# A change to a kernel

A Trainium2 kernel in Tile for eight cores. Each change is traced through the code before it is run; then its result is given, and at the end why.

## The inputs

From the reference program:

~~~python
kernel_name = 'mk_decoder_preln_d1_seqx_r4_4f6002'
~~~

The reference program's inputs, by name, type and shape, before any split over the cores:

~~~text
x: bfloat16 [4, 512, 256]
ctx_1024: bfloat16 [4, 64, 256]
L0_attn_Wq: bfloat16 [256, 256]
L0_attn_bq: bfloat16 [256]
L0_attn_Wk: bfloat16 [256, 256]
L0_attn_bk: bfloat16 [256]
L0_attn_Wv: bfloat16 [256, 256]
L0_attn_bv: bfloat16 [256]
L0_attn_Wo: bfloat16 [256, 256]
L0_attn_bo: bfloat16 [256]
L0_xattn_Wq: bfloat16 [256, 256]
L0_xattn_bq: bfloat16 [256]
L0_xattn_Wk: bfloat16 [256, 256]
L0_xattn_bk: bfloat16 [256]
L0_xattn_Wv: bfloat16 [256, 256]
L0_xattn_bv: bfloat16 [256]
L0_xattn_Wo: bfloat16 [256, 256]
L0_xattn_bo: bfloat16 [256]
L0_ffn_gate_w: bfloat16 [256, 32]
L0_ffn_shared_gate_w: bfloat16 [256, 512]
L0_ffn_shared_up_w: bfloat16 [256, 512]
L0_ffn_shared_down_w: bfloat16 [512, 256]
L0_ffn_routed_gate_w: bfloat16 [32, 256, 512]
L0_ffn_routed_up_w: bfloat16 [32, 256, 512]
L0_ffn_routed_down_w: bfloat16 [32, 512, 256]
~~~

## The kernel

This version passes the check below.

~~~python
import numpy as np
from concourse import bass, mybir
from concourse.kernels.custom_comms.mesh import tile_mesh_allgather_device
bf = mybir.dt.bfloat16
f16 = mybir.dt.float16
f32 = mybir.dt.float32
i32 = mybir.dt.int32
u32 = mybir.dt.uint32
ALU = mybir.AluOpType
ACT = mybir.ActivationFunctionType
AX = mybir.AxisListType
GROUPS = [list(range(8))]
BIG = 20000.0
CAP = 128
def input_shard_spec():
    return {
        "x": (("core_a", "core_b"), None, None),
        "ctx_1024": (("core_a", "core_b"), None, None),
    }
def _tables():
    p = np.arange(128)
    h = np.zeros((128, 348), np.float16)
    e = np.arange(32)
    h[:, 316:348] = 1024 * (e % 4) + 128 * (e // 4)
    h[:, 0:128] = np.eye(128)
    h[:, 128:160] = np.arange(32)
    h[:, 160:168] = np.arange(8)[None, :] * 128 + p[:, None]
    h[112:, 185] = BIG
    h[:, 188:316] = np.arange(1, 129)
    koh = np.zeros((16, 512), np.float16)
    blkind = np.zeros((128, 4, 128), np.float16)
    for kt in range(4):
        row = 8 * (kt // 2) + p // 16
        koh[row, kt * 128 + p] = 1
        blkind[p, kt, row] = 1
    koh[0] = 1
    q = np.arange(256)
    blkq = 8 * (q // 128) + (q % 128) // 16
    pen = (-BIG * (np.arange(16)[:, None] > blkq[None, :])).astype(np.float16)
    g = np.zeros((128, 128 + 512 + 256 + 8), np.float16)
    g[:, 0:128] = p[:, None] < p[None, :]
    g[:, 128:640] = blkind.reshape(128, 512)
    g[:16, 640:896] = pen < 0
    g[:, 896:904] = p[:, None] // 16 == np.arange(8)[None, :]
    core = np.zeros((8, 128, 9), np.float32)
    core[:, :, 0:8] = np.arange(8)[None, :] <= np.arange(8)[:, None, None]
    core[:, :, 8] = 4.0 * np.arange(8)[:, None]
    sel = np.zeros((16, 8, 128), np.float16)
    for i in range(16):
        sel[i, i // 2, 64 * (i % 2):64 * (i % 2) + 64] = 1
    return {"sel": sel, "first": h, "second": g, "koh": koh, "pen": pen, "core": core}
def kernel(tc, ins, outs):
    nc = tc.nc
    V, S, G, PE, SP = nc.vector, nc.scalar, nc.gpsimd, nc.tensor, nc.sync
    out = outs[0]
    T = {k: nc.inline_tensor(v, name="tb_" + k) for k, v in _tables().items()}
    with (
        tc.sbuf_pool(name="cst", bufs=1) as cp,
        tc.sbuf_pool(name="wk", bufs=2) as wk,
        tc.psum_pool(name="ps", bufs=3) as pp,
    ):
        def bank(tag, dt=f32):
            bufs = {"a": 2, "b": 2, "c": 2, "o0": 1, "o1": 1}[tag]
            n = 512 if dt == f32 else 1024
            return pp.tile([128, n], dt, name="bk" + tag, tag=tag, bufs=bufs)
        def load(name, shape, dt, src, eng=None):
            tl = cp.tile(shape, dt, name=name)
            (eng or SP).dma_start(out=tl[:], in_=src)
            return tl
        S.preload_act_table_set("exp_and_others")
        warm = cp.tile([128, 512], f16, name="warm")
        V.memset(warm[:], 0.0)
        wps = bank("b")
        for i in range(9):
            PE.matmul(wps[:], lhsT=warm[:, 0:128], rhs=warm[:], start=True, stop=True)
        X = cp.tile([128, 2, 2, 256], bf, name="X")
        xv = ins["x"][0].rearrange("(t p two) d -> p t two d", t=2, two=2)
        W = {}
        def load_w(a, m, eng):
            W[a, m] = load(f"w_{a}{m}", [128, 2, 256], bf, ins[f"L0_{a}_{m}"].rearrange("(c p) i -> p c i", p=128), eng)
        SP.dma_start(out=X[:, 0], in_=xv[:, 0])
        first = load("first", [128, 348], f16, T["first"][:], S)
        base32 = first[:, 316:348]
        SP.dma_start(out=X[:, 1], in_=xv[:, 1])
        load_w("attn", "Wk", S)
        load_w("attn", "Wq", SP)
        load_w("attn", "Wv", S)
        ident16 = first[:, 0:128]
        iota32 = first[:, 128:160]
        tokid = first[:, 160:168]
        negz = first[:, 184:186]
        iota128 = first[:, 188:316]
        ident32 = cp.tile([128, 128], f32, name="ident32")
        V.tensor_copy(ident32[:], ident16)
        identb = cp.tile([128, 128], bf, name="identb")
        G.tensor_copy(identb[:], ident16)
        bcol = {}
        for a in ("attn", "xattn"):
            for m in ("bk", "bq", "bv"):
                tb = cp.tile([128, 2], bf, name=f"bb_{a}{m}")
                G.dma_start(out=tb[:], in_=ins[f"L0_{a}_{m}"].rearrange("(c p) -> p c", p=128))
                tl = cp.tile([128, 2], f32, name=f"b_{a}{m}")
                G.tensor_scalar_mul(tl[:], tb[:], 0.25 if m == "bq" else 1.0)
                bcol[a, m] = tl
        brow = {}
        for a in ("attn", "xattn"):
            tl = cp.tile([128, 256], bf, name=f"bo_{a}")
            G.dma_start(out=tl[:], in_=ins[f"L0_{a}_bo"][:].partition_broadcast(128))
            brow[a] = tl
        Qp = cp.tile([128, 2, 8, 256], f16, name="Qp")
        Kst = cp.tile([128, 8, 512], f16, name="Kst")
        V.memset(Qp[64:128, 0], 0.0)
        G.memset(Qp[0:64, 1], 0.0)
        for e in range(2):
            SP.dma_start(out=Qp[64 * e:64 * e + 16, e], in_=T["pen"][:].unsqueeze(1).broadcast_to((16, 8, 256)))
            SP.dma_start(out=Kst[64 * e:64 * e + 16], in_=T["koh"][:].unsqueeze(1).broadcast_to((16, 8, 512)))
        sel = cp.tile([128, 8, 128], f16, name="sel")
        G.memset(sel[:], 0.0)
        SP.dma_start(out=sel[0:16], in_=T["sel"][:])
        nmt = cp.tile([128, 2, 128], f16, name="nmt")
        G.memset(nmt[:], 0.0)
        NM = cp.tile([128, 2, 8, 128], f16, name="NM")
        G.memset(NM[:], 0.0)
        negz32 = cp.tile([128, 2], f32, name="negz32")
        G.tensor_copy(negz32[:], negz)
        def stats(src):
            n = len(src)
            st = wk.tile([128, n, 6], f32, name=f"st{n}", bufs=4)
            mv = wk.tile([128, n, 2], f32, name=f"mv{n}", bufs=4)
            for t in range(n):
                V.bn_stats(st[:, t, :], src[t])
                V.bn_aggr(mv[:, t, :], st[:, t, :])
            yield mv
            ve = wk.tile([128, n], f32, name=f"ve{n}", bufs=4)
            V.tensor_scalar(ve[:], mv[:, :, 1], 1e-5, 256.0, ALU.add, ALU.mult)
            y = wk.tile([128, n], f32, name=f"ry{n}", bufs=4)
            V.tensor_scalar(y[:].bitcast(i32), ve[:].bitcast(i32), -0.5, 1597463007.0, ALU.mult, ALU.add)
            a = wk.tile([128, n], f32, name=f"ra{n}", bufs=4)
            for c in (3.0, 12.0):
                if n == 1:
                    V.scalar_tensor_tensor(a[:], y[:], ve[:], y[:], ALU.mult, ALU.mult)
                else:
                    V.tensor_tensor(a[:], y[:], ve[:], ALU.mult)
                    V.tensor_tensor(a[:], a[:], y[:], ALU.mult)
                V.scalar_tensor_tensor(y[:], a[:], -c, y[:], ALU.add, ALU.mult)
            return mv, y
        def layernorm(src, h):
            mv, r = yield from stats(src)
            for t in range(len(src)):
                V.tensor_scalar(h[:, t, :], src[t], mv[:, t, 0:1], r[:, t:t + 1], ALU.subtract, ALU.mult)
            return mv, r
        def weight_t(a, m, scale=1.0):
            wt = cp.tile([128, 2, 256], bf, name=f"wt_{a}{m}")
            ps = bank("b", bf)
            for ic in range(2):
                for oc in range(2):
                    PE.transpose(ps[:, ic * 256 + oc * 128: ic * 256 + oc * 128 + 128], W[a, m][:, oc, ic * 128:(ic + 1) * 128], identb[:])
            S.activation(wt[:].rearrange("p c o -> p (c o)"), ps[:, 0:512], ACT.Copy, scale=scale)
            return wt
        WkT = weight_t("attn", "Wk")
        WqT = weight_t("attn", "Wq", 0.25)
        WvT = weight_t("attn", "Wv")
        hT = [cp.tile([128, 2, 2, 2, 128], f16, name=f"h1T{z}") for z in range(2)]
        for t in range(2):
            h1 = wk.tile([128, 2, 256], f32, name="h1")
            for _ in layernorm([X[:, t, 0], X[:, t, 1]], h1):
                pass
            ps = bank("a")
            for ic in range(2):
                for two in range(2):
                    PE.transpose(ps[:, (2 * ic + two) * 128:(2 * ic + two + 1) * 128], h1[:, two, ic * 128:(ic + 1) * 128], ident32[:])
            p4 = ps[:].rearrange("p (c w q) -> p c (w q)", c=2, w=2)
            S.activation(hT[0][:, :, t].rearrange("p c w q -> p c (w q)"), p4, ACT.Copy)
            V.tensor_tensor(hT[1][:, :, t].rearrange("p c w q -> p c (w q)"), p4, hT[0][:, :, t].rearrange("p c w q -> p c (w q)"), ALU.subtract)
        par = PE.partition_id() % 2
        kd = nc.dram_tensor("kd", [2, 128, 3, 512], f16)
        qd = nc.dram_tensor("qd", [2, 128, 3, 256], f16)
        khl = cp.tile([128, 2, 3, 512], f16, name="khl")
        qhl = cp.tile([128, 2, 3, 256], f16, name="qhl")
        for oc in range(2):
            psk = bank("b")
            for t in range(2):
                n = 0
                for ic in range(2):
                    for hl in range(2):
                        PE.matmul(psk[:, t * 256:(t + 1) * 256], lhsT=WkT[:, ic, oc * 128:(oc + 1) * 128], rhs=hT[hl][:, ic, t].rearrange("p w q -> p (w q)"), start=n == 0, stop=n == 3)
                        n += 1
            psq = bank("a")
            n = 0
            for ic in range(2):
                for hl in range(2):
                    PE.matmul(psq[:, 0:256], lhsT=WqT[:, ic, oc * 128:(oc + 1) * 128], rhs=hT[hl][:, ic, :, bass.ds(par, 1), :].rearrange("p t o q -> p t (o q)"), start=n == 0, stop=n == 3)
                    n += 1
            S.activation(khl[:, oc, 0], psk[:], ACT.Identity, bias=bcol["attn", "bk"][:, oc:oc + 1])
            S.activation(qhl[:, oc, 1], psq[:, 0:256], ACT.Identity, bias=bcol["attn", "bq"][:, oc:oc + 1])
            V.scalar_tensor_tensor(khl[:, oc, 1], psk[:], bcol["attn", "bk"][:, oc:oc + 1], khl[:, oc, 0], ALU.add, ALU.subtract)
            V.tensor_copy(khl[:, oc, 2], khl[:, oc, 0])
            V.scalar_tensor_tensor(qhl[:, oc, 0], psq[:, 0:256], bcol["attn", "bq"][:, oc:oc + 1], qhl[:, oc, 1], ALU.add, ALU.subtract)
            V.tensor_copy(qhl[:, oc, 2], qhl[:, oc, 1])
            SP.dma_start(out=kd[oc], in_=khl[:, oc])
            SP.dma_start(out=qd[oc], in_=qhl[:, oc])
        for oc in range(2):
            for e in range(2):
                SP.dma_start(out=Kst[64 * e + 16:64 * e + 64, 4 * oc:4 * oc + 4], in_=kd[oc].rearrange("(i e d) r f -> e (d r) i f", e=2, d=16)[e])
            for e in range(2):
                SP.dma_start(out=Qp[64 * e + 16:64 * e + 64, e, 4 * oc:4 * oc + 4], in_=qd[oc].rearrange("(i e d) r f -> e (d r) i f", e=2, d=16)[e])
        pid = SP.partition_id()
        Xo = cp.tile([128, 2, 1, 256], bf, name="Xo")
        SP.dma_start(out=Xo[:], in_=xv[:, :, bass.ds(pid % 2, 1), :])
        second = load("second", [128, 904], f16, T["second"][:])
        tri16 = second[:, 0:128]
        blkind = second[:, 128:640].rearrange("p (k b) -> p k b", k=4)
        cmask = second[:, 640:896]
        hmask = second[:, 896:904]
        load_w("attn", "Wo", SP)
        load_w("xattn", "Wk", SP)
        load_w("xattn", "Wv", SP)
        ctxs = load("ctxs", [64, 256], bf, ins["ctx_1024"][0])
        load_w("xattn", "Wq", SP)
        load_w("xattn", "Wo", SP)
        gatew = load("gatew", [128, 2, 32], bf, ins["L0_ffn_gate_w"].rearrange("(c p) e -> p c e", p=128))
        core = load("core", [128, 9], f32, T["core"][bass.ds(pid, 1)].rearrange("o p t -> (o p) t"))
        rle = core[:, 0:8]
        c4 = core[:, 8:9]
        sg = load("sg", [128, 2, 512], bf, ins["L0_ffn_shared_gate_w"].rearrange("(c p) e -> p c e", p=128))
        su = load("su", [128, 2, 512], bf, ins["L0_ffn_shared_up_w"].rearrange("(c p) e -> p c e", p=128))
        sd = load("sd", [128, 4, 256], bf, ins["L0_ffn_shared_down_w"].rearrange("(c p) e -> p c e", p=128))
        rg = load("rg", [128, 4, 2, 512], bf, ins["L0_ffn_routed_gate_w"][bass.ds(pid * 4, 4)].rearrange("e (c p) i -> p e c i", p=128))
        ru = load("ru", [128, 4, 2, 512], bf, ins["L0_ffn_routed_up_w"][bass.ds(pid * 4, 4)].rearrange("e (c p) i -> p e c i", p=128))
        rd = load("rd", [128, 4, 4, 256], bf, ins["L0_ffn_routed_down_w"][bass.ds(pid * 4, 4)].rearrange("e (c p) i -> p e c i", p=128))
        Va = cp.tile([128, 4, 16, 17], f16, name="Va")
        G.memset(Va[:, :, :, 16:17], 1.0)
        for t in range(2):
            psv = bank("a")
            for two in range(2):
                n = 0
                for ic in range(2):
                    for hl in range(2):
                        PE.matmul(psv[:, two * 256:(two + 1) * 256], lhsT=hT[hl][:, ic, t, two, :], rhs=WvT[:, ic, :], start=n == 0, stop=n == 3)
                        n += 1
            V.tensor_copy(Va[:, 2 * t:2 * t + 2, :, 0:16], psv[:].rearrange("p (t h d) -> p t h d", t=2, h=16))
        psb = bank("a")
        for kt in range(4):
            PE.matmul(psb[:, 0:272], lhsT=blkind[:, kt, :], rhs=Va[:, kt].rearrange("p h d -> p (h d)"), start=kt == 0, stop=kt == 3)
        Vb = cp.tile([128, 272], f16, name="Vb")
        S.activation(Vb[:], psb[:, 0:272], ACT.Copy)
        SV = cp.tile([128, 2, 272], f32, name="SV")
        for t in range(2):
            pss = bank("a")
            PE.matmul(pss[:, 0:272], lhsT=cmask[:, t * 128:(t + 1) * 128], rhs=Vb[:], start=True, stop=True)
            S.activation(SV[:, t, :], pss[:, 0:272], ACT.Copy)
        def out_const(a, wt):
            bvb = cp.tile([128, 2, 128], bf, name="bvb" + a)
            for ic in range(2):
                G.tensor_scalar(bvb[:, ic, :], ones16[:], bcol[a, "bv"][:, ic:ic + 1], None, ALU.mult)
            ps = bank("c")
            for ic in range(2):
                PE.matmul(ps[:, 0:256], lhsT=bvb[:, ic, :], rhs=wt[:, ic, :], start=ic == 0, stop=ic == 1)
            r = cp.tile([128, 256], f32, name="oc" + a)
            V.tensor_tensor(r[:], ps[:, 0:256], brow[a][:], ALU.add)
            return r
        ones16 = cp.tile([128, 128], f16, name="ones16")
        G.memset(ones16[:], 1.0)
        WoT = weight_t("attn", "Wo")
        XkT = weight_t("xattn", "Wk")
        XvT = weight_t("xattn", "Wv")
        XqT = weight_t("xattn", "Wq", 0.25)
        XoT = weight_t("xattn", "Wo")
        oc1 = out_const("attn", WoT)
        oc2 = out_const("xattn", XoT)
        xb = cp.tile([128, 2, 256], f32, name="xb")
        for t in range(2):
            G.tensor_tensor(xb[:, t], Xo[:, t, 0], oc1[:], ALU.add)
        cT = cp.tile([128, 2, 2, 64], bf, name="cT")
        psc = bank("b", bf)
        for ic in range(2):
            PE.transpose(psc[:, ic * 64:ic * 64 + 64], ctxs[:, ic * 128:(ic + 1) * 128], identb[0:64, 0:64])
        for r in range(2):
            V.tensor_copy(cT[:, :, r, :], psc[:, 0:128].rearrange("p (c k) -> p c k", c=2))
        psk = bank("b")
        for oc in range(2):
            for ic in range(2):
                PE.matmul(psk[:, oc * 64:oc * 64 + 64], lhsT=XkT[:, ic, oc * 128:(oc + 1) * 128], rhs=cT[:, ic, 0, :], start=ic == 0, stop=ic == 1)
        k2s = cp.tile([128, 2, 2, 64], f16, name="k2s")
        K2 = cp.tile([128, 2, 2, 8, 64], f16, name="K2")
        for oc in range(2):
            S.activation(k2s[:, 0, oc], psk[:, oc * 64:oc * 64 + 64], ACT.Identity, bias=bcol["xattn", "bk"][:, oc:oc + 1])
            V.scalar_tensor_tensor(k2s[:, 1, oc], psk[:, oc * 64:oc * 64 + 64], bcol["xattn", "bk"][:, oc:oc + 1], k2s[:, 0, oc], ALU.add, ALU.subtract)
            for hl in range(2):
                G.tensor_tensor(K2[:, hl, oc], k2s[:, hl, oc].unsqueeze(1).broadcast_to((128, 8, 64)), hmask.unsqueeze(2).broadcast_to((128, 8, 64)), ALU.mult)
        V2 = cp.tile([128, 8, 2, 17], f16, name="V2")
        G.memset(V2[:], 0.0)
        G.memset(V2[0:64, :, 0, 16:17], 1.0)
        G.memset(V2[64:128, :, 1, 16:17], 1.0)
        psv = bank("b")
        for ic in range(2):
            PE.matmul(psv[:, 0:256], lhsT=cT[:, ic].rearrange("p r k -> p (r k)"), rhs=XvT[:, ic, :], start=ic == 0, stop=ic == 1)
        pv4 = psv[:, 0:256].rearrange("p (j e d) -> p j e d", j=8, e=2)
        for e in range(2):
            V.tensor_copy(V2[64 * e:64 * e + 64, :, e, 0:16], pv4[64 * e:64 * e + 64, :, e, :])
        x1 = cp.tile([128, 2, 256], f32, name="x1")
        x1b = cp.tile([128, 2, 256], f32, name="x1b")
        x2 = cp.tile([128, 2, 256], f32, name="x2")
        x3 = cp.tile([128, 2, 256], f32, name="x3")
        h3 = cp.tile([128, 2, 256], f32, name="h3")
        h3T = cp.tile([128, 2, 2, 128], f16, name="h3T")
        eix = cp.tile([128, 2, 8], u32, name="eix")
        meta = cp.tile([128, 2, 8], u32, name="meta")
        yall = cp.tile([128, 2, 8, 256], bf, name="yall")
        agx = [nc.dram_tensor(f"agx{t}", [1024, 256], bf) for t in range(2)]
        ret = [nc.dram_tensor(f"ret{t}", [4, 8, 128, 256], bf) for t in range(2)]
        xs = [cp.tile([128, 256], bf, name=f"xs{t}") for t in range(2)]
        gsum = cp.tile([128, 32], f32, name="gsum")
        psg = bank("c")
        for ic in range(2):
            PE.matmul(psg[:, 0:32], lhsT=ones16[:], rhs=gatew[:, ic, :], start=ic == 0, stop=ic == 1)
        V.tensor_scalar(gsum[:], psg[:, 0:32], -1.0, None, ALU.mult)
        O = [bank("o0"), bank("o1")]
        def max_units():
            late = None
            for t in range(2):
                q = slice(128 * t, 128 * t + 128)
                for g in range(4):
                    mx = wk.tile([128, 2, 2], f32, name="mx", bufs=3)
                    for u in range(2 + 2 * t):
                        if t == 0:
                            j = 2 * g + u
                            s0 = bank("a")
                            for e in range(2):
                                PE.matmul(s0[:, e * 256:(e + 1) * 256], lhsT=Qp[:, e, j, q], rhs=Kst[:, j, 0:256], start=True, stop=True)
                            V.reduce_max(mx[:, u, :], s0[:].rearrange("p (e k) -> p e k", e=2), axis=AX.X)
                        else:
                            j, e = 2 * g + u // 2, u % 2
                            s1 = bank("a")
                            PE.matmul(s1[:], lhsT=Qp[:, e, j, q], rhs=Kst[:, j, :], start=True, stop=True)
                            V.reduce_max(mx[:, u // 2, e:e + 1], s1[:], axis=AX.X)
                        if late:
                            late()
                            late = None
                        yield
                    V.tensor_scalar(NM[:, t, 2 * g:2 * g + 2, 0:128:64], mx[:], -1.0, negz32[:, t:t + 1], ALU.mult, ALU.min)
                    def late(t=t, g=g, q=q):
                        ps = bank("c" if t == 0 else "b", f16)
                        for i in range(2):
                            PE.transpose(ps[:, i * 128:(i + 1) * 128], NM[:, t, 2 * g + i, :], ident16)
                        for e in range(2):
                            S.activation(Qp[64 * e:64 * e + 1, e, 2 * g:2 * g + 2, q], ps[64 * e:64 * e + 1, 0:256].rearrange("p (j q) -> p j q", j=2), ACT.Copy)
            late()
            yield
        def attention_units():
            pv = None
            for t in range(2):
                q = slice(128 * t, 128 * t + 128)
                for j in range(8):
                    for e in ((None,), (0, 1))[t]:
                        b = bank("b")
                        if t == 0:
                            b4 = b[:].rearrange("p (k e q) -> p k e q", k=2, e=2)
                            for n in range(4):
                                PE.matmul(b4[:, n % 2, n // 2], lhsT=Kst[:, j, (n % 2) * 128:(n % 2) * 128 + 128], rhs=Qp[:, n // 2, j, q], start=n == 0, stop=n == 3)
                        else:
                            for kt in range(4):
                                PE.matmul(b[:, kt * 128:(kt + 1) * 128], lhsT=Kst[:, j, kt * 128:(kt + 1) * 128], rhs=Qp[:, e, j, q], start=kt == 0, stop=kt == 3)
                        pT = wk.tile([128, 512], f16, name="pT", bufs=3)
                        S.activation(pT[:], b[:], ACT.Exp)
                        if pv:
                            pv()
                        def pv(t=t, j=j, e=e, pT=pT):
                            for ee in (0, 1) if t == 0 else (e,):
                                h = 2 * j + ee
                                nk = 2 + 2 * t
                                for kt in range(nk):
                                    c = kt * 256 + ee * 128 if t == 0 else kt * 128
                                    PE.matmul(O[t][:, h * 17:h * 17 + 17], lhsT=pT[:, c:c + 128], rhs=Va[:, kt, h, :], start=kt == 0, stop=kt == nk - 1)
                        yield
            pv()
            yield
        ex = [None, None]
        def masked_part(t):
            E = cp.tile([128, 16], f32, name=f"E{t}")
            S.activation(E[:].rearrange("p (j e) -> p j e", e=2), NM[:, t, :, 0:128:64], ACT.Exp)
            ex[t] = cp.tile([128, 16, 17], f32, name=f"ex{t}")
            G.tensor_tensor(ex[t][:], SV[:, t].rearrange("p (h d) -> p h d", h=16), E[:].unsqueeze(2).broadcast_to((128, 16, 17)), ALU.mult)
        def split(t, src, tag, box):
            hi = wk.tile([128, 2, 128], f16, name=f"hi{t}")
            lo = wk.tile([128, 2, 128], f16, name=f"lo{t}")
            ps = bank(tag)
            for ic in range(2):
                PE.transpose(ps[:, ic * 128:(ic + 1) * 128], src[:, ic * 128:(ic + 1) * 128], ident32[:])
            p3 = ps[:, 0:256].rearrange("p (c q) -> p c q", c=2)
            yield
            S.activation(hi[:], p3, ACT.Copy)
            yield
            V.tensor_tensor(lo[:], p3, hi[:], ALU.subtract)
            box[:] = [hi, lo]
        def times(ps, z, wt):
            n = 0
            for x in z:
                for ic in range(2):
                    PE.matmul(ps, lhsT=x[:, ic], rhs=wt[:, ic, :], start=n == 0, stop=n == 3)
                    n += 1
        def chain(t):
            A, Bk = ("c", "c") if t == 0 else ("a", "b")
            z = []
            tot = wk.tile([128, 16, 17], f32, name=f"tot{t}")
            V.tensor_tensor(tot[:], O[t][:, 0:272].rearrange("p (h d) -> p h d", h=16), ex[t][:], ALU.add)
            rc = wk.tile([128, 16], f32, name=f"rc{t}")
            V.reciprocal(rc[:], tot[:, :, 16])
            cx = wk.tile([128, 256], f32, name=f"cx{t}")
            V.tensor_tensor(cx[:].rearrange("p (h d) -> p h d", h=16), tot[:, :, 0:16], rc[:].unsqueeze(2).broadcast_to((128, 16, 16)), ALU.mult)
            yield
            yield from split(t, cx, A, z)
            yield
            ps = bank(Bk)
            times(ps[:, 0:256], z, WoT)
            yield
            V.tensor_tensor(x1[:, t], ps[:, 0:256], xb[:, t], ALU.add)
            h2 = wk.tile([128, 1, 256], f32, name=f"h2{t}")
            yield from layernorm([x1[:, t]], h2)
            yield
            yield from split(t, h2[:, 0], A, z)
            G.tensor_tensor(x1b[:, t], x1[:, t], oc2[:], ALU.add)
            yield
            q2 = wk.tile([128, 2, 2, 128], f16, name=f"q2{t}")
            psq = bank(Bk)
            for oc in range(2):
                n = 0
                for x in z:
                    for ic in range(2):
                        PE.matmul(psq[:, oc * 128:(oc + 1) * 128], lhsT=XqT[:, ic, oc * 128:(oc + 1) * 128], rhs=x[:, ic], start=n == 0, stop=n == 3)
                        n += 1
            yield
            bq = bcol["xattn", "bq"]
            for oc in range(2):
                S.activation(q2[:, 0, oc], psq[:, oc * 128:(oc + 1) * 128], ACT.Identity, bias=bq[:, oc:oc + 1])
            yield
            mx = wk.tile([128, 16], f32, name=f"mx2{t}")
            ss = []
            for oc in range(2):
                ss.append(bank(A))
                PE.matmul(ss[oc][:], lhsT=q2[:, 0, oc], rhs=K2[:, 0, oc].rearrange("p h k -> p (h k)"), start=True, stop=True)
                V.scalar_tensor_tensor(q2[:, 1, oc], psq[:, oc * 128:(oc + 1) * 128], bq[:, oc:oc + 1], q2[:, 0, oc], ALU.add, ALU.subtract)
            yield
            V.reduce_max(mx[:, 0:8], ss[0][:].rearrange("p (h k) -> p h k", h=8), axis=AX.X)
            yield
            V.reduce_max(mx[:, 8:16], ss[1][:].rearrange("p (h k) -> p h k", h=8), axis=AX.X)
            def scores(oc, b):
                for j in range(4):
                    n = j
                    for a, c in ((0, 0), (0, 1), (1, 0)):
                        PE.matmul(b[:, j * 128:(j + 1) * 128], lhsT=K2[:, a, oc, 2 * j:2 * j + 2, :].rearrange("p h k -> p (h k)"), rhs=q2[:, c, oc], start=n == 0, stop=False)
                        n += 1
            def shift(oc, b):
                for j in range(4):
                    PE.matmul(b[:, j * 128:(j + 1) * 128], lhsT=sel[:, oc * 4 + j, :], rhs=nmt[:, t], start=False, stop=j == 3)
                p2 = wk.tile([128, 512], f16, name=f"p2{t}")
                S.activation(p2[:], b[:], ACT.Exp)
                return p2
            def pv2(oc, p2):
                for j in range(4):
                    jj = oc * 4 + j
                    PE.matmul(O2[:, jj * 34:jj * 34 + 34], lhsT=p2[:, j * 128:(j + 1) * 128], rhs=V2[:, jj].rearrange("p e d -> p (e d)"), start=True, stop=True)
            b0 = bank(Bk)
            scores(0, b0)
            nm2 = wk.tile([128, 16], f16, name=f"nm2{t}")
            V.tensor_scalar(nm2[:], mx[:], -1.0, None, ALU.mult)
            yield
            pn = bank(A, f16)
            PE.transpose(pn[0:16, 0:128], nm2[:], ident16)
            V.tensor_copy(nmt[0:16, t, :], pn[0:16, 0:128])
            yield
            O2 = bank(f"o{t}")
            b1 = bank(A)
            scores(1, b1)
            p20 = shift(0, b0)
            yield
            p21 = shift(1, b1)
            yield
            pv2(0, p20)
            yield
            pv2(1, p21)
            yield
            tot2 = O2[:, 0:272].rearrange("p (h d) -> p h d", h=16)
            V.reciprocal(rc[:], tot2[:, :, 16])
            V.tensor_tensor(cx[:].rearrange("p (h d) -> p h d", h=16), tot2[:, :, 0:16], rc[:].unsqueeze(2).broadcast_to((128, 16, 16)), ALU.mult)
            yield
            yield from split(t, cx, A, z)
            yield
            ps = bank(Bk)
            times(ps[:, 0:256], z, XoT)
            yield
            V.tensor_tensor(x2[:, t], ps[:, 0:256], x1b[:, t], ALU.add)
            yield ROUTER
            yield from split(t, x2[:, t], A, z)
            st = stats([x2[:, t]])
            mv = next(st)
            yield
            psl = bank(Bk)
            times(psl[:, 0:32], z, gatew)
            lc = wk.tile([128, 32], f32, name=f"lc{t}")
            V.scalar_tensor_tensor(lc[:], gsum[:], mv[:, 0, 0:1], psl[:, 0:32], ALU.mult, ALU.add)
            top = wk.tile([128, 8], f32, name=f"top{t}")
            V.max(top[:], lc[:])
            V.max_index(eix[:, t], top[:], lc[:])
            tile_mesh_allgather_device(tc, meta[:, t], eix[:, t, 0:1], "R p t -> S p (R t)", replica_groups=GROUPS, stream=f"m{t}")
            yield
            try:
                while True:
                    next(st)
            except StopIteration as end:
                r = end.value[1]
            sc = wk.tile([128, 1], f32, name=f"sc{t}")
            V.tensor_scalar(sc[:], top[:, 0:1], r[:], 0.5, ALU.mult, ALU.mult)
            S.activation(sc[:], sc[:], ACT.Tanh)
            V.tensor_scalar(h3[:, t], x2[:, t], mv[:, 0, 0:1], r[:], ALU.subtract, ALU.mult)
            V.tensor_scalar(sc[:], sc[:], 0.5, 0.5, ALU.mult, ALU.add)
            V.tensor_scalar(xs[t][:], h3[:, t], sc[:], None, ALU.mult)
            tile_mesh_allgather_device(tc, agx[t][:].rearrange("(r p) d -> p r d", p=128), xs[t][:], "R p d -> S p R d", replica_groups=GROUPS, stream=f"x{t}")
            yield
        def swiglu(t, xT, wg, wu, wd, box):
            pg, pu = bank("b"), bank("c")
            for ps, w in ((pg, wg), (pu, wu)):
                for I in range(4):
                    for ic in range(2):
                        PE.matmul(ps[:, I * 128:(I + 1) * 128], lhsT=w[:, ic, I * 128:(I + 1) * 128], rhs=xT[:, ic], start=ic == 0, stop=ic == 1)
                if ps is pg:
                    th = wk.tile([128, 512], f32, name="th", bufs=3)
                    S.activation(th[:], pg[:], ACT.Tanh, scale=0.5)
            yield
            V.scalar_tensor_tensor(th[:], th[:], 1.0, pg[:], ALU.add, ALU.mult)
            act = wk.tile([128, 512], bf, name="act", bufs=3)
            V.tensor_tensor(act[:], th[:], pu[:], ALU.mult)
            yield
            ps = bank("o1")
            for I in range(4):
                PE.matmul(ps[:, 0:256], lhsT=act[:, I * 128:(I + 1) * 128], rhs=wd[:, I, :], start=I == 0, stop=I == 3)
            box[:] = [ps]
        def shared(t):
            ps = bank("o0")
            for ic in range(2):
                PE.transpose(ps[:, ic * 128:(ic + 1) * 128], h3[:, t, ic * 128:(ic + 1) * 128], ident32[:])
            S.activation(h3T[:, t], ps[:, 0:256].rearrange("p (c q) -> p c q", c=2), ACT.Copy)
            yield
            box = []
            yield from swiglu(t, h3T[:, t], sg, su, sd, box)
            V.scalar_tensor_tensor(x3[:, t], box[0][:, 0:256], 0.5, x2[:, t], ALU.mult, ALU.add)
            yield
        lst = [cp.tile([128, 4], i32, name=f"lst{t}") for t in range(2)]
        ri = [cp.tile([128, 1], i32, name=f"ri{t}") for t in range(2)]
        def lists(t):
            eloc = wk.tile([128, 8], f32, name="eloc")
            V.tensor_scalar(eloc[:], meta[:, t], c4, None, ALU.subtract)
            oh = wk.tile([128, 4, 8], f16, name="oh")
            V.tensor_tensor(oh[:], eloc[:].unsqueeze(1).broadcast_to((128, 4, 8)), iota32[:, 0:4].unsqueeze(2).broadcast_to((128, 4, 8)), ALU.is_equal)
            yield
            cnt = wk.tile([128, 4], f16, name="cnt")
            with nc.allow_low_precision("counts up to 8"):
                V.reduce_sum(cnt[:], oh[:], axis=AX.X)
            pb = bank(("o0", "a")[t])
            PE.matmul(pb[:, 0:4], lhsT=tri16, rhs=cnt[:], start=True, stop=True)
            inc = wk.tile([128, 4, 8], f32, name="inc")
            for e in range(4):
                V.tensor_tensor_scan(inc[:, e], ones16[:, 0:8], oh[:, e], 0.0, ALU.mult, ALU.add)
            A = wk.tile([128, 8, 4], f16, name="A")
            V.tensor_tensor(A[:], oh[:].rearrange("p e c -> p c e"), tokid.unsqueeze(2).broadcast_to((128, 8, 4)), ALU.mult)
            yield
            V.tensor_tensor(inc[:], inc[:], pb[:, 0:4].unsqueeze(2).broadcast_to((128, 4, 8)), ALU.add)
            V.tensor_tensor(inc[:], inc[:], oh[:], ALU.mult)
            pos = wk.tile([128, 8], f32, name="pos")
            V.reduce_sum(pos[:], inc[:].rearrange("p e c -> p c e"), axis=AX.X)
            yield
            B = wk.tile([128, 8, 128], f16, name="B")
            pl = bank(("o0", "a")[t])
            for c in range(8):
                V.tensor_scalar(B[:, c, :], iota128, pos[:, c:c + 1], None, ALU.is_equal)
                PE.matmul(pl[:, 0:4], lhsT=B[:, c, :], rhs=A[:, c, :], start=c == 0, stop=c == 7)
                if c % 2 == 1:
                    yield
            V.tensor_copy(lst[t][:], pl[:, 0:4])
            yield
        def gathers(t):
            xg = []
            for e in range(4):
                g = wk.tile([128, 256], bf, name="xg", bufs=8)
                G.indirect_dma_start(out=g[:], out_offset=None, in_=agx[t][:], in_offset=bass.IndirectOffsetOnAxis(ap=lst[t][:, e:e + 1].bitcast(u32), axis=0))
                xg.append(g)
            return xg
        def expert(t, e, xg):
            px = bank("o0", bf)
            for ic in range(2):
                PE.transpose(px[:, ic * 128:(ic + 1) * 128], xg[:, ic * 128:(ic + 1) * 128], identb[:])
            xT = wk.tile([128, 2, 128], bf, name="xT", bufs=3)
            S.activation(xT[:].rearrange("p c q -> p (c q)"), px[:, 0:256], ACT.Copy)
            yield
            box = []
            yield from swiglu(t, xT, rg[:, e], ru[:, e], rd[:, e], box)
            ye = wk.tile([128, 256], bf, name="ye", bufs=4)
            S.activation(ye[:], box[0][:, 0:256], ACT.Copy, scale=0.5)
            tile_mesh_allgather_device(tc, ret[t][e].rearrange("r p d -> p r d"), ye[:], "R p d -> S p R d", replica_groups=GROUPS, stream=f"r{t}{e}")
            yield
        def pipeline(gens):
            gens, live = list(gens), []
            while gens or live:
                if gens:
                    live.insert(0, gens.pop(0))
                live = [g for g in live if next(g, g) is not g]
                yield
        big = cp.tile([128, 2], f32, name="big")
        ok = cp.tile([128, 2], f32, name="ok")
        late = cp.tile([128, 2, 32], f32, name="late")
        def rows(t):
            own = wk.tile([128, 1], f32, name="own")
            V.tensor_copy(own[:], eix[:, t, 0:1])
            m = wk.tile([128, 8], f32, name="mb")
            V.tensor_copy(m[:], meta[:, t])
            oh = wk.tile([128, 32, 8], f16, name="oh32")
            V.tensor_tensor(oh[:], m[:].unsqueeze(1).broadcast_to((128, 32, 8)), iota32.unsqueeze(2).broadcast_to((128, 32, 8)), ALU.is_equal)
            yield
            cnt = wk.tile([128, 32], f16, name="cnt32")
            with nc.allow_low_precision("counts up to 8"):
                V.reduce_sum(cnt[:], oh[:], axis=AX.X)
            pb = bank("a")
            PE.matmul(pb[:, 0:32], lhsT=tri16, rhs=cnt[:], start=True, stop=False)
            PE.matmul(pb[:, 32:64], lhsT=ones16[:], rhs=cnt[:], start=False, stop=True)
            base = wk.tile([128, 32], f32, name="base")
            V.scalar_tensor_tensor(base[:], iota32, own[:], base32, ALU.is_equal, ALU.mult)
            row = wk.tile([128, 1], f32, name="row")
            V.reduce_sum(row[:], base[:], axis=AX.X)
            sel32 = wk.tile([128, 40], f32, name="sel32")
            V.scalar_tensor_tensor(sel32[:, 32:40], m[:], own[:], rle, ALU.is_equal, ALU.mult)
            yield
            V.scalar_tensor_tensor(sel32[:, 0:32], iota32, own[:], pb[:, 0:32], ALU.is_equal, ALU.mult)
            V.reduce_max(big[:, t:t + 1], pb[:, 32:64], axis=AX.X)
            pos = wk.tile([128, 1], f32, name="pos1")
            V.reduce_sum(pos[:], sel32[:], axis=AX.X)
            V.tensor_scalar(ok[:, t:t + 1], pos[:], CAP + 0.5, None, ALU.is_lt)
            V.tensor_scalar(pos[:], pos[:], float(CAP), -1.0, ALU.min, ALU.add)
            V.tensor_tensor(ri[t][:], pos[:], row[:], ALU.add)
            nh = wk.tile([128, 1], f32, name="nh")
            V.tensor_scalar(nh[:], ok[:, t:t + 1], -0.5, 0.5, ALU.mult, ALU.add)
            V.tensor_scalar(late[:, t], iota32, own[:], nh[:], ALU.is_equal, ALU.mult)
            yield
        flag = cp.tile([128, 1], i32, name="flag")
        def overflow():
            V.tensor_tensor(flag[:], big[:, 0:1], big[:, 1:2], ALU.max)
            most = nc.values_load(flag[0:1, 0:1], min_val=0, max_val=1024)
            with tc.If(most > CAP):
                xsT = []
                for t in range(2):
                    px = bank("o0", bf)
                    for ic in range(2):
                        PE.transpose(px[:, ic * 128:(ic + 1) * 128], xs[t][:, ic * 128:(ic + 1) * 128], identb[:])
                    xsT.append(wk.tile([128, 2, 128], bf, name="xT", bufs=3))
                    S.activation(xsT[t][:].rearrange("p c q -> p (c q)"), px[:, 0:256], ACT.Copy)
                with tc.For_i(0, 32, 1) as i:
                    w = []
                    for m, c in (("gate", 2), ("up", 2), ("down", 4)):
                        w.append(wk.tile([128, c, 1024 // c], bf, name="ow" + m, bufs=1))
                        SP.dma_start(out=w[-1][:], in_=ins[f"L0_ffn_routed_{m}_w"][bass.ds(i, 1)].rearrange("o (c p) f -> p (o c) f", p=128))
                    for t in range(2):
                        box = []
                        run(swiglu(t, xsT[t], *w, box))
                        V.scalar_tensor_tensor(x3[:, t], box[0][:, 0:256], late[:, t, bass.ds(i, 1)], x3[:, t], ALU.mult, ALU.add)
        def collect(t):
            yg = wk.tile([128, 256], bf, name="yg")
            G.indirect_dma_start(out=yg[:], out_offset=None, in_=ret[t][:].rearrange("e r p d -> (e r p) d"), in_offset=bass.IndirectOffsetOnAxis(ap=ri[t][:].bitcast(u32), axis=0))
            yield
            yo = wk.tile([128, 256], bf, name="yo")
            V.scalar_tensor_tensor(yo[:], yg[:], ok[:, t:t + 1], x3[:, t], ALU.mult, ALU.add)
            tile_mesh_allgather_device(tc, yall[:, t], yo[:], "R p d -> S p R d", replica_groups=GROUPS, stream=f"y{t}")
            for hf in range(2):
                ov = out[2 * hf:2 * hf + 2].rearrange("b (t p two) d -> t p b two d", t=2, two=2)[t]
                (SP, (SP, S)[t])[hf].dma_start(out=ov, in_=yall[:, t, 4 * hf:4 * hf + 4].rearrange("p (b two) d -> p b two d", two=2))
            yield
        def run(gen, n=10 ** 6):
            for _ in range(n):
                if next(gen, gen) is gen:
                    return False
            return True
        def weave(a, b):
            while run(a, 1):
                run(b, 1)
        ROUTER = "router"
        shared_early = 5
        EN = mybir.EngineType
        mu, au, ch0, ch1 = max_units(), attention_units(), chain(0), chain(1)
        run(mu, 5)
        for i in range(8):
            run(au, 1)
            run(mu, 1)
            if i == 4:
                masked_part(0)
        run(au, 1)
        run(ch0)
        run(mu, 1)
        for i in range(15):
            run(au, 1)
            run(mu, 1)
        masked_part(1)
        run(mu)
        run(au)
        run(ch1, 7)
        with tc.manual_schedule(engines={EN.PE, EN.DVE, EN.Activation, EN.Pool}):
            xg = [[], []]
            def batch0():
                yield from lists(0)
                xg[0] = gathers(0)
                yield
            def expert_at(t, e):
                yield from expert(t, e, xg[t][e])
            p = pipeline([shared(0)] + [expert_at(0, e) for e in range(4)] + [shared(1)] + [expert_at(1, e) for e in range(4)])
            b0 = batch0()
            run(ch1, 2)
            while next(ch1) is not ROUTER:
                if not run(b0, 1) and shared_early:
                    run(p, 1)
                    shared_early -= 1
            run(ch1)
            run(p, 0)
            run(lists(1))
            xg[1] = gathers(1)
            run(p, 2)
            run(rows(0))
            run(p, 4)
            run(rows(1))
            run(p)
            overflow()
            run(collect(0))
            run(collect(1))
~~~

## The check

Each version is built for the chip and then run in the instruction-level simulator with its race detector on. The run must end, and the outputs must be finite and agree with the reference within bounds. A version can fail by a data race, a semaphore race, a deadlock, NaN or inf, wrong values, a read of memory that it has not written, or a refusal by the build. The simulator fills memory that was never written with NaN and refuses most reads of bytes that still belong to an earlier tile. Tile gives a tile its slot at its first write; tiles of one tag take their slots in the order in which the code first writes them, while other ready work may be reordered; a deadlock over slots is found when the kernel is built.

## Change 1, to the kernel above

~~~diff
--- before.py
+++ after.py
@@ -316,6 +316,7 @@
             PE.matmul(psg[:, 0:32], lhsT=ones16[:], rhs=gatew[:, ic, :], start=ic == 0, stop=ic == 1)
         V.tensor_scalar(gsum[:], psg[:, 0:32], -1.0, None, ALU.mult)
         O = [bank("o0"), bank("o1")]
+        SUB, ROUND, ROUTER = "sub", "round", "router"
         def max_units():
             late = None
             for t in range(2):
@@ -526,8 +527,10 @@
                 if ps is pg:
                     th = wk.tile([128, 512], f32, name="th", bufs=3)
                     S.activation(th[:], pg[:], ACT.Tanh, scale=0.5)
+                    yield SUB
             yield
             V.scalar_tensor_tensor(th[:], th[:], 1.0, pg[:], ALU.add, ALU.mult)
+            yield SUB
             act = wk.tile([128, 512], bf, name="act", bufs=3)
             V.tensor_tensor(act[:], th[:], pu[:], ALU.mult)
             yield
@@ -603,8 +606,16 @@
             while gens or live:
                 if gens:
                     live.insert(0, gens.pop(0))
-                live = [g for g in live if next(g, g) is not g]
-                yield
+                for g in list(live):
+                    while (got := next(g, g)) is SUB:
+                        yield SUB
+                    if got is g:
+                        live.remove(g)
+                    yield SUB
+                yield ROUND
+        def rounds(p, n):
+            while n and (got := next(p, p)) is not p:
+                n -= got is ROUND
         big = cp.tile([128, 2], f32, name="big")
         ok = cp.tile([128, 2], f32, name="ok")
         late = cp.tile([128, 2, 32], f32, name="late")
@@ -680,8 +691,6 @@
         def weave(a, b):
             while run(a, 1):
                 run(b, 1)
-        ROUTER = "router"
-        shared_early = 5
         EN = mybir.EngineType
         mu, au, ch0, ch1 = max_units(), attention_units(), chain(0), chain(1)
         run(mu, 5)
@@ -691,39 +700,42 @@
             if i == 4:
                 masked_part(0)
         run(au, 1)
-        run(ch0)
         run(mu, 1)
         for i in range(15):
             run(au, 1)
             run(mu, 1)
+            run(ch0, 2)
         masked_part(1)
         run(mu)
         run(au)
         run(ch1, 7)
         with tc.manual_schedule(engines={EN.PE, EN.DVE, EN.Activation, EN.Pool}):
             xg = [[], []]
-            def batch0():
+            def expert_at(t, e):
+                yield from expert(t, e, xg[t][e])
+            p = pipeline([shared(0)] + [expert_at(0, e) for e in range(4)] + [shared(1)] + [expert_at(1, e) for e in range(4)])
+            def first():
+                yield from ch0
                 yield from lists(0)
                 xg[0] = gathers(0)
                 yield
-            def expert_at(t, e):
-                yield from expert(t, e, xg[t][e])
-            p = pipeline([shared(0)] + [expert_at(0, e) for e in range(4)] + [shared(1)] + [expert_at(1, e) for e in range(4)])
-            b0 = batch0()
-            run(ch1, 2)
+            bg = first()
             while next(ch1) is not ROUTER:
-                if not run(b0, 1) and shared_early:
+                if not run(bg, 1):
                     run(p, 1)
-                    shared_early -= 1
+            run(bg)
             run(ch1)
-            run(p, 0)
+            rounds(p, 0)
             run(lists(1))
             xg[1] = gathers(1)
-            run(p, 2)
+            rounds(p, 3)
             run(rows(0))
-            run(p, 4)
+            rounds(p, 4)
             run(rows(1))
             run(p)
             overflow()
-            run(collect(0))
-            run(collect(1))
+            c0, c1 = collect(0), collect(1)
+            run(c0, 1)
+            run(c1, 1)
+            run(c0)
+            run(c1)
~~~

### Trace

1. The hunks in order.
   - `SUB, ROUND, ROUTER` are defined after `O`. The later `ROUTER` and `shared_early` are removed.
   - `swiglu` gains two `yield SUB`: one after the `pg` matmuls and tanh, one between the two VectorE operations. Tags: PSUM "b", "c", "o1"; wk `th`, `act`.
   - `pipeline` now yields after each generator step and once per round; `rounds` counts rounds.
   - `run(ch0)` is split into 15 calls of `run(ch0, 2)`. The remainder goes into `first()`, inside the manual schedule, followed by `lists(0)` and `gathers(0)`.
   - The ROUTER loop starts one trip pair earlier and runs `p` one sub-step at a time without the limit of 5.
   - Rounds of 3, 4 and the rest follow; the two `collect` generators are interleaved.

2. Names. `chain` uses `ROUTER` when it is advanced, and the name is bound before any advance. `rounds(p, 0)` advances nothing. In `overflow`, `run(swiglu(...))` drains every yield whatever its value, and `shared` and `expert` pass SUB on with `yield from`. These close.

3. Yields of `chain`, counted. y1 after `cx`; split y2, y3; y4; y5 after `times`; y6 from `stats`; y7; split y8, y9; y10; y11 after `psq`; y12; y13 after `ss`; y14; y15 after `nm2`; y16; y17 and y18 the shifts; y19 and y20 `pv2`; y21; split y22, y23; y24; y25 after `times(ps[:, 0:256], z, XoT)`; y26 is ROUTER; split y27, y28; y29; y30 after the meta allgather; y31 the end.

4. `ch0` in the attention loop. 15 trips of 2 consume y1 to y30, so the meta allgather is written in the last trip. Does `ch0` read `O[0]` before it is complete? The ninth `run(au, 1)` writes the first t=1 unit and calls the deferred `pv()` of t=0, j=7, before the first `ch0` step. `ex[0]` comes from `masked_part(0)` at i == 4, and the t=0 `late` for g=3 was called in max unit 9, before that. Closed.

5. Does "c" collide between `ch0` and the max units? `late` uses "c" only for t=0, and its last call is max unit 9, before `ch0` starts. Attention uses "b" and the t=1 max units use "a". In `ch0`, `psq`, `ss[0]` and `ss[1]` all use "c" with two slots; `ss[1]` waits for `psq`'s last reader, which does not depend on `ss[1]`. That part (y13) is still outside the manual schedule, where ready work may be reordered. Closed.

6. Wk tags with 4 buffers: `st1`, `mv1`, `ve1`, `ry1`, `ra1` each get two tiles from each chain, four in all. No slot is reused, whatever the new order. Closed.

7. Units in the manual block. `run(ch1, 7)` consumes y7. The loop `while next(ch1) is not ROUTER` then obtains y8 to y26, and its body runs for y8 to y25, 18 times. `bg` has 1 yield left from `ch0`, 8 from `lists(0)` (after `oh`, `A`, `pos`, four in the c loop, `lst`) and 1 after `gathers`: 10. So bodies y8 to y17 advance `bg`. From y18 `run(bg, 1)` returns False, and `run(p, 1)` runs at y18 to y25: 8 units.

8. The 8 units of `p`:
   - unit 1: shared(0) transpose; unit 2: ROUND.
   - unit 3: expert(0,0) `px` and `xT`; `xg[0]` is set by then.
   - unit 4 (after y21): shared(0) writes `pg` in "b", tanh, SUB.
   - unit 5: shared(0) `pu`; unit 6: ROUND.
   - unit 7: `live` is [expert(0,1), expert(0,0), shared(0)] because of `live.insert(0, ...)`; expert(0,1) does its `px`.
   - unit 8 (after y25): expert(0,0) writes its own `pg` in "b", tanh, SUB.

   Shared(0)'s next step, `V.scalar_tensor_tensor(th[:], th[:], 1.0, pg[:], ...)`, which is the last reader of its `pg`, comes only after expert(0,0)'s units in that round.

9. Are two slots of "b" enough here? `bank` gives "b" `bufs` 2, and `chain(1)` has Bk = "b". The first writes, in code order:
   - shared `pg`, at unit 4;
   - `ps` for `XoT`, before y25;
   - expert(0,0) `pg`, at unit 8;
   - `psl`, in `run(ch1)` after ROUTER.

   The `b0` tile of `ch1` was last read by the exp at y17, so it is free.

10. Expert(0,0)'s `pg` needs a slot while shared `pg` and `ps` hold both. `ps` has its last reader in `V.tensor_tensor(x2[:, t], ps[:, 0:256], x1b[:, t], ALU.add)`, VectorE work written just after unit 8 and fed by an earlier matmul. If a slot freed by any tile may be taken, expert `pg` proceeds there. If the slot of the oldest tile had to be taken, it would wait for shared(0)'s VectorE reader.

11. Then `psl = bank(Bk)` and `times(psl[:, 0:32], z, gatew)` in `run(ch1)`. The holders are now shared `pg` and expert(0,0) `pg`. Both still have a VectorE reader that is written after `run(ch1)`: it is reached in `rounds(p, 3)`, beyond `lists(1)`. The block is `tc.manual_schedule(engines={EN.PE, EN.DVE, ...})`, which takes these engines in the order written. On VectorE, `V.scalar_tensor_tensor(lc[:], ..., psl[:, 0:32], ...)` precedes both `pg` readers. So `psl` waits for a slot, the slot waits for a `pg` reader, that reader stands behind `lc` in the VectorE order, and `lc` waits for `psl`. The Trainium skill's PSUM and TensorE pages say that the VectorE queue is strict FIFO and that matmuls stay in program order, so no matmul and no VectorE operation overtakes in hardware either. The stricter slot choice of step 10 also stops: shared(0)'s reader stands behind `lo` of the x2 split, whose transposes follow expert `pg` on TensorE.

12. Checked against the passing code: there whole rounds ran. The loop spanned y10 to y26, `b0` had 9 steps, and five full rounds followed y19 to y23. After a full round only one `pg` is still unread, because the earlier swiglu had done its VectorE step in that round. One slot of "b" was left for `ps` and then for `psl`. The count agrees with that version passing; the new stop in mid-round (unit 8) is what leaves two unread.

13. Remaining places. In the rest of `p` the order of first writes within a round is unchanged. In the tail, `yg` and `yo` have two buffers and one tile per t, and each `collect` still gathers before its combine. Nothing more found.

14. Weighing. The cycle at `psl` follows from the counts of steps 3, 7 and 8 and does not depend on timing, only on the manual order holding for VectorE and TensorE. A deadlock over slots is found when the kernel is built, so it is met before any numeric or race check. The forecast is a deadlock over tag "b".

Verdict before the run: it deadlocks (chance of passing: 8 in 100).

### Result

The version deadlocked.

~~~text
concourse.bass_interp.DeadlockException: Deadlock detected!
Tile bkb_1322 (needed by I-1323, InstMatmult from kernel.py::401) is waiting for a slot of tag 'b' of pool 'ps' (bufs=2); all of that tag's slots are held by bkb_1261, bkb_1298.
If the tiles on a line above must be live at the same time, raise bufs= for their tag or give some of them another tag.
Core 0, ins I-1324, InstMatmult from kernel.py::401 deadlocked waiting for instruction I-1323, InstMatmult from kernel.py::401 to start in instruction I-1324
Core 0, ins I-1325, InstMatmult from kernel.py::401 deadlocked waiting for instruction I-1324, InstMatmult from kernel.py::401 to start in instruction I-1325
Core 0, ins I-1328, InstTensorScalarPtr from kernel.py::502 deadlocked waiting for instruction I-1326, InstMatmult from kernel.py::401 to complete in instruction I-1328
Core 0, ins I-1330, InstMax from kernel.py::504 deadlocked waiting for instruction I-1328, InstTensorScalarPtr from kernel.py::502 to complete in instruction I-1330
Core 0, ins I-1331, InstMaxIndex from kernel.py::505 deadlocked waiting for instruction I-1330, InstMax from kernel.py::504 to complete in instruction I-1331
Core 0, ins I-1331, InstMaxIndex from kernel.py::505 deadlocked waiting for instruction I-1328, InstTensorScalarPtr from kernel.py::502 to complete in instruction I-1331
Core 0, ins I-1337, InstRemoteDMABroadcastHostgenTriggerAnt from custom_comms/mesh.py::144 deadlocked waiting for instruction I-1331, InstMaxIndex from kernel.py::505 to complete in instruction I-1337
Core 0, ins I-1338, InstRemoteWaitInc from custom_comms/mesh.py::156 deadlocked waiting for instruction I-1337, InstRemoteDMABroadcastHostgenTriggerAnt from custom_comms/mesh.py::144 to complete in instruction I-1338
Core 0, ins I-1340, InstTensorScalarPtr from kernels/tile_own_66
~~~

## Trying a fix

Step 11 found this: bkb_1322 is `psl`, I-1323 its first matmul, I-1328 `lc`; bkb_1261 and bkb_1298 are the `pg` tiles of `shared(0)` and `expert_at(0, 0)`. The round opened in the loop is to close before `run(ch1)`, which is one way to free a slot; `rounds(p, 3)` then owes two.

~~~diff
--- before.py
+++ after.py
@@ -725,9 +725,10 @@
                     run(p, 1)
             run(bg)
+            rounds(p, 1)
             run(ch1)
             rounds(p, 0)
             run(lists(1))
             xg[1] = gathers(1)
-            rounds(p, 3)
+            rounds(p, 2)
             run(rows(0))
             rounds(p, 4)
~~~

Closing round three puts the reader of shared `pg` ahead of `lc` on VectorE, so one "b" slot serves `psl`. The `x2` add is already written, so expert `pg` gets its slot. Tag "c" peaks at two `pu` tiles and `chain(1)` uses none. Five rounds still precede `rows(0)`, and later calls stop at round ends. A fault in the split `ch0` or the interleaved `collect` tail could still have been hidden. Chance of passing: 85 in 100.

The patched version passed the check.

The pass confirms that closing the open round before `run(ch1)` removes the deadlock; the patched version was not run on a chip. The patch cures the fault. It gives up the chance to write the router tail of `ch1` ahead of the rest of round three. `rounds(p, 2)` only keeps the count of five rounds, and no run tested it alone. By the same count, stopping the loop one unit of `p` earlier would also leave a slot for `psl`; no run tried it.

## Why change 1 failed

The rule comes from the code and the message: "b" has two slots, and PE and DVE keep the written order under `manual_schedule`. A tile can therefore wait only for a slot whose last reader does not itself stand behind, or depend on, work that needs the tile. The reader may be written later than the tile's first write: expert(0,0)'s `pg` waits for the `x2` add, which is written after it, and gets its slot. The change stopped the loop in mid-round with two `pg` tiles unread. Both their VectorE readers stand behind `lc`, and `lc` needs `psl`. Before the change, `p` advanced in whole rounds, and a whole round leaves at most one `pg` unread, so one slot of "b" stayed free for `ps` and then for `psl`.

On a chip. The build stops while the instructions are being ordered, so no program exists and nothing reaches a chip.

The trace in hindsight. Steps 8 to 11 decided it: eight units, two unread `pg` tiles, then `psl`; they hold. The recount agrees: 18 bodies, 10 for `bg`, 8 for `p`; in the passing kernel 16 bodies, 9 for `b0`, then five whole rounds.

Step 10 left open which freed slot a tile may take. The stop at `psl` instead of at expert(0,0)'s `pg` fits its first branch, where `pg` takes the slot that `ps` gave up. The patched version still writes expert(0,0)'s `pg` at unit 8 and passes. That does not tell the branches apart, since the closed round also puts shared(0)'s reader ahead of `lo` on VectorE. It showed no second fault, so the checks of the other tags in steps 5, 6 and 13 agree with the run.

To carry over. When a change adds suspension points inside generators that share the slots of a tag under a manual schedule, count the tiles whose last reader is still unwritten at each point where another stream allocates that tag. If they fill the slots, check whether one of those readers can run without the work that needs the new tile; if none can, the order deadlocks. Check also which generator in a round steps first.
